# A change to a kernel

A Trainium2 kernel in raw Bass for eight cores. Each change is traced through the code before it is run; then its result is given, and at the end why.

## The inputs

From the reference program:

~~~python
kernel_name = 'mk_sandwich_d1_jaxref_1024_1348f0'
def setup_inputs(seed: int = 0):
    np.random.seed(seed)
    _w = jnp.asarray
    def _L0_attn_setup():
        import jax, jax.numpy as jnp
        import numpy as np
        H = 16
        D = 64
        W = 256
        def _sliding_window_attn(q, k, v, S):
            B = q.shape[0]
            C = S // W
            qc = q.reshape(B, H, C, W, D)
            def window(x):
                xp = jnp.pad(x, ((0, 0), (0, 0), (W, W), (0, 0)))
                xr = xp.reshape(B, H, C + 2, W, D)
                return jnp.concatenate([xr[:, :, i:i + C] for i in range(3)], axis=3)
            kc, vc = (window(k), window(v))
            i = jnp.arange(W)[:, None]
            j = jnp.arange(3 * W)[None, :]
            band = jnp.abs(j - W - i) <= W
            kpos = jnp.arange(C)[:, None, None] * W + (j - W)[None]
            valid = band[None] & (kpos >= 0) & (kpos < S)
            scores = jnp.einsum('bhcqd,bhckd->bhcqk', qc, kc)
            scores = jnp.where(valid[None, None], scores, -jnp.inf)
            probs = jax.nn.softmax(scores, axis=-1)
            out = jnp.einsum('bhcqk,bhckd->bhcqd', probs, vc)
            return out.reshape(B, H, S, D)
        key = jax.random.key(seed)
        ks = jax.random.split(key, 7)
        B, S, E = (2, 4096, 1024)
        init = lambda k, shape: jax.random.normal(k, shape, jnp.float32) * 0.02
        return {'hidden_states': jax.random.normal(ks[0], (B, S, E), jnp.float32), 'Wq': init(ks[1], (E, E)), 'bq': init(ks[2], (E,)), 'Wk': init(ks[3], (E, E)), 'bk': init(ks[4], (E,)), 'Wv': init(ks[5], (E, E)), 'bv': init(ks[6], (E,))}
    _L0_attn_in = _L0_attn_setup()
    def _L0_ffn_setup():
        import jax, jax.numpy as jnp
        import numpy as np
        HIDDEN = 1024
        INTER = 4096
        key = jax.random.key(seed)
        k1, k2, k3, k4, k5 = jax.random.split(key, 5)
        hidden_states = jax.random.normal(k1, (4, 2048, HIDDEN), dtype=jnp.float32)
        W1 = jax.random.normal(k2, (HIDDEN, INTER), dtype=jnp.float32) * (1.0 / np.sqrt(HIDDEN))
        b1 = jax.random.normal(k3, (INTER,), dtype=jnp.float32) * 0.02
        W2 = jax.random.normal(k4, (INTER, HIDDEN), dtype=jnp.float32) * (1.0 / np.sqrt(INTER))
        b2 = jax.random.normal(k5, (HIDDEN,), dtype=jnp.float32) * 0.02
        return {'hidden_states': hidden_states, 'W1': W1, 'b1': b1, 'W2': W2, 'b2': b2}
    _L0_ffn_in = _L0_ffn_setup()
    _d = {
        "L0_attn_hidden_states": _L0_attn_in["hidden_states"],
        "L0_attn_Wq": _L0_attn_in["Wq"],
        "L0_attn_bq": _L0_attn_in["bq"],
        "L0_attn_Wk": _L0_attn_in["Wk"],
        "L0_attn_bk": _L0_attn_in["bk"],
        "L0_attn_Wv": _L0_attn_in["Wv"],
        "L0_attn_bv": _L0_attn_in["bv"],
        "L0_ffn_W1": _L0_ffn_in["W1"],
        "L0_ffn_b1": _L0_ffn_in["b1"],
        "L0_ffn_W2": _L0_ffn_in["W2"],
        "L0_ffn_b2": _L0_ffn_in["b2"],
    }
    _x0 = _d["L0_attn_hidden_states"]
    _d["L0_attn_hidden_states"] = jax.random.normal(jax.random.fold_in(jax.random.key(seed), 1), (4, 8192, 1024), dtype=_x0.dtype)
    del _x0
    return _d
~~~

## The kernel

This version passes the check below. Parts that the changes do not touch are left out, as marked.

~~~python
import numpy as np
import ml_dtypes
import concourse.bass as bass
import concourse.mybir as mybir
from concourse.bass_utils import run_bass_kernel_spmd
F32 = mybir.dt.float32
BF16 = mybir.dt.bfloat16
AX = mybir.AxisListType.X
ALU = mybir.AluOpType
ACT = mybir.ActivationFunctionType
E = 1024
H = 16
D = 64
SEQ = 8192
TOK = 4096
HT = TOK + 512
NKT = HT // 128
NGRP = NKT // 4
NQUAD = TOK // 512
NU = NQUAD * 8
RING = 8
VRING = 12
VW = H * 65
EPS = 1e-5
INTER = 4096
NST = TOK // 512
ARENA = 16512
PAIR_OF = {3: 0, 4: 1, 2: 2, 7: 2, 0: 3, 5: 3, 1: 4, 6: 4}
PAIR_TILES = {0: (3,), 1: (4,), 2: (2, 7), 3: (0, 5), 4: (1, 6)}
MASKED = {0: (384, 512, 0), 1: (0, 128, 128), 2: (256, 512, 0), 3: (0, 256, 0), 4: (128, 384, 0)}
def q_range(t):
    return max(0, t - 4), min(3, t)
def q_tiles(g):
    return [q for q in range(4 * g - 2, 4 * g + 2) if 0 <= q < 4 * NQUAD]
def ring_runs(tile, n):
    out = []
    done = 0
    while done < n:
        slot = (tile + done) % RING
        run = min(n - done, RING - slot)
        out.append((done * 128, slot * 128, run * 128))
        done += run
    return out
def halves(name):
    return [("pj", name, 0), ("pj", name, 1)]
def kq(g, c):
    return halves(("k", g, c)) + (halves(("q", g, c)) if q_tiles(g) else [])
def vee(g, half):
    return [p for t in range(4 * g, 4 * g + 4) for p in halves(("v", t, half))]
BATCHES = [(0, 2), (2, 2), (4, 2), (6, 2)] + [(4 * g, 4) for g in range(2, NGRP)]
BATCH_OF = {t: n for n, (t0, m) in enumerate(BATCHES) for t in range(t0, t0 + m)}
def norm(n):
    t0, m = BATCHES[n]
    tiles = range(t0, t0 + m)
    return ([(kind, t) for t in tiles for kind in ("l0", "l1")] + [("rs", n), ("nm", n)] +
            [(kind, t) for t in tiles for kind in ("ap", "tr")])
def turned(n):
    t0, m = BATCHES[n]
    return [("pt", t, half) for t in range(t0, t0 + m) for half in range(2)]
def prelude():
    return (norm(0) + turned(0) + norm(1) + turned(1) + norm(2) + kq(0, 0) + kq(0, 1) + turned(2) + norm(3) +
            kq(0, 2) + turned(3) + kq(1, 0) + kq(1, 1))
PREP = ("a0", "a1", "am", "ax", "b0", "b1", "bn", "st")
def slot_order():
    first, last = -7, 5 * (NU - 1) + 11
    extra = {s: [] for s in range(first, last)}
    def spread(parts, s0, s1):
        for i, part in enumerate(parts):
            extra[s0 + i * (s1 - s0) // len(parts)].append(part)
    spread(kq(1, 2) + vee(0, 0) + kq(0, 3) + kq(1, 3) + vee(1, 0), -7, 6)
    late = vee(0, 1) + vee(1, 1)
    parts = []
    for c in range(4, 8):
        parts += kq(0, c) + kq(1, c) + late[4 * (c - 4):4 * (c - 3)]
    spread(parts, 6, 25)
    spread(vee(2, 0) + vee(2, 1), 26, 43)
    for i in range(4):
# ... lines 78 to 128 left out
H_EARLY = [24, 25, 26, 27, 28, 29, 30, 31, 16, 17, 18, 19]
H_FIRST = H_EARLY + [20, 21, 22, 23] + [4 * k + i for k in (0, 2, 1, 3) for i in range(4)]
W2_FIRST = [4 * k + i for k in (0, 2, 1, 3, 4, 5, 6, 7) for i in range(4)]
def ffn_order():
    order = []
    for s in range(NST):
        if s > 0:
            order.append(("f1", s - 1, 3))
        for i, ci in enumerate(H_FIRST if s == 0 else range(32)):
            if i >= len(H_EARLY) or s > 0:
                order.append(("h", s, ci))
            if s > 0 and i == 1:
                order.append(("f2", s - 1, 3))
            if s + 1 < NST:
                k = i // 8
                if i % 8 == 0:
                    order.append(("ld", s + 1, k))
                if i % 8 == 3:
                    order += [(step, s + 1, k) for step in PREP[:4]]
                if i % 8 == 7:
                    order += [(step, s + 1, k) for step in PREP[4:]]
        if s + 1 < NST:
            order.append(("xt", s + 1))
# ... lines 152 to 156 left out
def build_program():
    nc = bass.Bass("TRN2", target_bir_lowering=False)
    x_d = nc.dram_tensor("x", [HT, E], F32, kind="ExternalInput")
    wk_d = nc.dram_tensor("wk", [8, 128, E], F32, kind="ExternalInput")
    wq_d = nc.dram_tensor("wq", [8, 128, E], F32, kind="ExternalInput")
    wv_d = nc.dram_tensor("wv", [2, 128, 4096], F32, kind="ExternalInput")
    w1_d = nc.dram_tensor("w1", [8, 128, 4096], F32, kind="ExternalInput")
    w2_d = nc.dram_tensor("w2", [8, 128, 4096], F32, kind="ExternalInput")
    bq_d = nc.dram_tensor("bq", [128, 8], F32, kind="ExternalInput")
    bk_d = nc.dram_tensor("bk", [128, 8], F32, kind="ExternalInput")
    b1_d = nc.dram_tensor("b1", [128, 32], F32, kind="ExternalInput")
    bv_d = nc.dram_tensor("bv", [128, E], F32, kind="ExternalInput")
    b2_d = nc.dram_tensor("b2", [128, E], F32, kind="ExternalInput")
    valid_d = nc.dram_tensor("valid", [128, 4], F32, kind="ExternalInput")
    masks_d = nc.dram_tensor("masks", [128, 512], BF16, kind="ExternalInput")
    ident_d = nc.dram_tensor("ident", [128, 128], BF16, kind="ExternalInput")
    o_d = nc.dram_tensor("o", [TOK, E], F32, kind="ExternalOutput")
    ctx_d = nc.dram_tensor("ctx", [TOK, E], F32, kind="Internal")
    x2_d = nc.dram_tensor("x2", [TOK, E], F32, kind="Internal")
    w1b_d = nc.dram_tensor("w1b", [8, 128, 4096], BF16, kind="Internal")
    w2b_d = nc.dram_tensor("w2b", [8, 128, 4096], BF16, kind="Internal")
    top = ARENA
    def place(name, shape, dtype, at=None):
        nonlocal top
        size = shape[1] * (4 if dtype == F32 else 2)
        if at is None:
            at = top
            top += (size + 31) // 32 * 32
        return nc.alloc_sbuf_tensor_at(name, shape, dtype, offset=at)
    ident = place("ident_sb", [128, 128], BF16)
    ones = place("ones_sb", [128, 128], BF16)
    masks = place("masks_sb", [128, 512], BF16)
    bk = place("bk_sb", [128, 8], F32)
    bq = place("bq_sb", [128, 8], F32)
    bqs = place("bqs_sb", [128, 8], F32)
    b1 = place("b1_sb", [128, 32], F32)
    b2 = place("b2_sb", [128, E], F32)
    valid = place("valid_sb", [128, 4], F32)
    eps = place("eps_sb", [128, 1], F32)
    st = place("st_sb", [128, 48], F32)
    mv = place("mv_sb", [128, 8], F32)
# ... lines 198 to 220 left out
    kT = place("kT_sb", [128, 8 * RING * 128], BF16, r2)
# ... lines 222 to 224 left out
    xe = [place(f"xe_sb{i}", [128, E], F32, r2 + 32768 + 4096 * i) for i in range(4)]
    v_sb = place("v_sb", [128, VRING * VW], BF16, r3)
    bv = place("bv_sb", [128, E], F32, r3 + 24960)
    mT = [place(f"mT_sb{i}", [128, 512], BF16, r3 + 29056 + 1024 * i) for i in range(2)]
    x_sb = [place(f"x_sb{i}", [128, E], F32, r4 + 4096 * i) for i in range(4)]
    xn = [place(f"xn_sb{i}", [128, E], BF16, r4 + 16384 + 2048 * i) for i in range(4)]
# ... lines 231 to 236 left out
    x2 = [place(f"x2_sb{i}", [128, E], F32, r4 + 4096 * i) for i in range(2)]
# ... lines 238 to 242 left out
    def x_of(t):
        return xe[t - 4] if 4 <= t < 8 else x_sb[t % 4]
    def h_of(ci):
        return hb[:, ci * 512:ci * 512 + 512] if ci < 16 else ha[:, (ci - 16) * 512:(ci - 15) * 512]
    def w2_of(ic):
        return w2a[:, ic * 1024:ic * 1024 + 1024] if ic < 24 else w2b[:, (ic - 24) * 1024:(ic - 23) * 1024]
    ps = nc.alloc_psum_tensor("ps", [128, 4096], F32)
    ps_S = ps[:, 0:1024]
# ... lines 251 to 255 left out
    sem = nc.alloc_semaphore
    s_const = sem("const_loaded")
# ... lines 258 to 260 left out
    s_set = sem("constants_set")
    s_x = [sem(f"x_loaded{i}") for i in range(4)]
    s_xe = [sem(f"x_early_loaded{i}") for i in range(4)]
    s_bv = sem("bv_loaded")
    s_b2 = sem("b2_loaded")
    s_ln = sem("ln1_stats")
    s_mv = sem("ln1_meanvar")
    s_lv = sem("ln1_log")
    s_rs = sem("ln1_rstd")
    s_nm = sem("ln1_nmr")
    s_ap = sem("ln1_applied")
    s_xt = [[sem(f"xnT_written{b}_{i}") for i in range(4)] for b in range(3)]
    s_pt = sem("x_turned")
    s_ta = sem("xnT_written_by_scalar")
    s_tv = sem("xnT_written_by_vector")
    s_pj = sem("pj_filled")
    s_ja = sem("pj_emptied_by_scalar")
    s_jv = sem("pj_emptied_by_vector")
    s_one = sem("v_edge_done")
    s_S = sem("scores_filled")
    s_mx = sem("scores_maxed")
    s_neg = sem("negmax")
# ... lines 283 to 295 left out
    s_x2 = [sem(f"x2_loaded{i}") for i in range(2)]
# ... lines 297 to 322 left out
    use, filled, emptied = {}, {}, {}
# ... lines 324 to 346 left out
    def pair_no(u, p):
        return 5 * u + p + 1
    def prep_no(s, k):
        return 4 * s + k
    def turned_x(g):
        return [(s_ta, 4 * g + 4), (s_tv, 4 * g + 4)] if g < 2 else [
            (s_xt[g % 3][i], 16 * (g // 3 + g % 3 // 2)) for i in range(4)]
    def turn_view(t, half):
        g, i = divmod(t, 4)
        return xnT[g][:].rearrange("p (c t) -> p c t", c=8)[:, 4 * half:4 * half + 4, 128 * i:128 * i + 128]
    def turn_bank(t, half):
        n = t % 2 * 2 + half
        return ps[:, 512 * n:512 * n + 512]
    def x_loaded(t):
        return (s_xe[t - 4], 16) if 4 <= t < 8 else (s_x[t % 4], 16 * max(1, t // 4))
    def tensor_program(pe):
        pe.wait_ge(s_const, 16 * 6)
        pe.wait_ge(s_set, 5)
        for it in order:
            kind = it[0]
            if kind == "S":
                u, p = it[1], it[2]
                g, j = divmod(u, 8)
                pe.wait_ge(*emptied[("k", g + 1, j)])
                pe.wait_ge(*emptied[("q", g + 1, j)])
                if p < 4:
                    work = [(4 * g + p, run) for run in ring_runs(4 * g + p, 4)]
                else:
                    work = [(4 * g + i, (128 * i, (4 * g + i + 4) % RING * 128, 128)) for i in range(4)]
                first = True
# ... lines 377 to 387 left out
                mm.then_inc(s_S, 1)
            elif kind == "pt":
                t, half = it[1], it[2]
                if t >= 2:
                    pe.wait_ge(s_tv if half else s_ta, t - 1)
                pe.wait_ge(s_ap, t + 1)
                for c in range(4):
                    mm = pe.matmul(turn_bank(t, half)[:, 128 * c:128 * c + 128],
                                   xn[t % 4][:, 512 * half + 128 * c:512 * half + 128 * c + 128], ident[:],
                                   start=True, stop=True)
                mm.then_inc(s_pt, 1)
            elif kind == "mT":
                u = it[1]
                n = use[it]
                pe.wait_ge(*emptied[user[n - 2]])
                for i in range(4):
                    mm = pe.matmul(ps_J[n % 2][:, 128 * i:128 * i + 128],
# ... lines 405 to 408 left out
            elif kind == "T":
                u, p = it[1], it[2]
                g, j = divmod(u, 8)
                pe.wait_ge(*emptied[("mT", u)])
                for hd in range(2):
                    rows = slice(64 * hd, 64 * hd + 64)
                    mm = pe.matmul(ps_T[:, 512 * hd:512 * hd + 512], ones[rows, :], mT[u % 2][rows, :],
                                   start=True, stop=False)
                    if hd == 0 and pair_no(u, p) > 1:
                        mm._wait_ge(s_ex, pair_no(u, p) - 1)
                for t in PAIR_TILES[p]:
                    a, b = q_range(t)
                    ks = (j * RING + (4 * g + t) % RING) * 128
                    qs = (j * RING + (4 * g + a) % RING) * 128
                    for hd in range(2):
                        rows = slice(64 * hd, 64 * hd + 64)
                        mm = pe.matmul(ps_T[:, 512 * hd + 128 * a:512 * hd + 128 * (b + 1)],
                                       kT[rows, ks:ks + 128], qT[rows, qs:qs + 128 * (b + 1 - a)],
                                       start=False, stop=(t == PAIR_TILES[p][-1]))
                mm.then_inc(s_T, 1)
            elif kind == "PV":
                u, k = it[1], it[2]
                g, j = divmod(u, 8)
                hd, qi = divmod(k, 4)
                head = 2 * j + hd
                if k == 0:
                    pe.wait_ge(*emptied[("v", 4 * g + 7, 1 if j >= 4 else 0)])
                    if g in (0, 2, NQUAD - 1) and j % 4 == 0:
                        pe.wait_ge(s_one, {0: 2, 2: 6, NQUAD - 1: 10}[g] + j // 2)
                if qi == 0 and u > 0:
                    pe.wait_ge(s_cx, 2 * u + hd - 1)
                for d in range(5):
                    t = qi + d
                    col = (2 * PAIR_OF[t] + hd) * 512 + 128 * qi
                    vs = (4 * g + t) % VRING * VW + 65 * head
                    mm = pe.matmul(ps_V[hd][:, 65 * qi:65 * qi + 65], pT[u % 2][:, col:col + 128],
                                   v_sb[:, vs:vs + 65], start=(d == 0), stop=(d == 4))
                    if d == 0 and k == 0:
                        mm._wait_ge(s_mk, 5 * (u + 1))
                mm.then_inc(s_PV, 1)
            elif kind == "pj":
# ... lines 450 to 475 left out
                for e8 in range(4 * half, 4 * half + 4):
# ... lines 477 to 481 left out
                    else:
                        w = wk if name[0] == "k" else wq
                        c = name[2]
                        qts = q_tiles(g)
                        a, m = (0, 512) if name[0] == "k" else ((qts[0] - 4 * g + 2) * 128, 128 * len(qts))
                        mm = pe.matmul(out[:, 0:m], w[:, c * 1024 + e8 * 128:c * 1024 + e8 * 128 + 128],
                                       xnT[g % 3][:, e8 * 512 + a:e8 * 512 + a + m],
                                       start=(e8 == 0), stop=(e8 == 7))
                    if e8 == 0 and n >= 2:
                        mm._wait_ge(*emptied[user[n - 2]])
                if half == 1:
                    mm.then_inc(s_pj, 1)
# ... lines 494 to 532 left out
    def vector_program(v):
# ... lines 534 to 538 left out
        def prepare(it):
            kind, s, k = it
            n = prep_no(s, k)
            xt = x2[n % 2]
            if kind == "a0":
                v.bn_stats(pst[:, 0:6], cl[:, 0:512])._wait_ge(s_cl, 16 * (n + 1)).then_inc(s_p1, 1)
            elif kind == "a1":
                v.bn_stats(pst[:, 6:12], cl[:, 512:1024])._wait_ge(s_cl, 16 * (n + 1)).then_inc(s_p1, 1)
                v.bn_aggr(pmv[:, 0:2], pst[:, 0:12])._wait_ge(s_p1, 4 * n + 2).then_inc(s_p2, 1)
            elif kind == "am":
                v.scalar_tensor_tensor(nma[:, n:n + 1], pmv[:, 0:1], -1.0, prs[:, 0:1],
                                       op0=ALU.mult, op1=ALU.mult)._wait_ge(s_p4, 2 * n + 1).then_inc(s_p5, 1)
            elif kind == "ax":
                v.wait_ge(s_x2[n % 2], 16 * (n // 2 + 1))
                v.scalar_tensor_tensor(xt[:], cl[:], prs[:, 0:1], xt[:],
                                       op0=ALU.mult, op1=ALU.add)._wait_ge(s_p4, 2 * n + 1).then_inc(s_xa, 1)
            elif kind == "b0":
                v.bn_stats(pst[:, 12:18], xt[:, 0:512])._wait_ge(s_xa, n + 1).then_inc(s_p1, 1)
            elif kind == "b1":
                v.bn_stats(pst[:, 18:24], xt[:, 512:1024])._wait_ge(s_xa, n + 1).then_inc(s_p1, 1)
                v.bn_aggr(pmv[:, 2:4], pst[:, 12:24])._wait_ge(s_p1, 4 * n + 4).then_inc(s_p2, 1)
            elif kind == "bn":
                v.scalar_tensor_tensor(pnm[:, 1:2], pmv[:, 2:3], -1.0, prs[:, 1:2],
                                       op0=ALU.mult, op1=ALU.mult)._wait_ge(s_p4, 2 * n + 2).then_inc(s_p5, 1)
        for it in order:
            kind = it[0]
            if kind == "l0":
                t = it[1]
                i = t % 4
                if t >= 4:
                    v.wait_ge(s_mv, t - 3)
                v.bn_stats(st[:, 12 * i:12 * i + 6], x_of(t)[:, 0:512])._wait_ge(*x_loaded(t)).then_inc(s_ln, 1)
            elif kind == "l1":
                t = it[1]
                i = t % 4
                v.bn_stats(st[:, 12 * i + 6:12 * i + 12], x_of(t)[:, 512:1024])._wait_ge(*x_loaded(t)).then_inc(s_ln, 1)
                if t >= 4:
                    v.wait_ge(s_ap, t - 3)
                v.bn_aggr(mv[:, 2 * i:2 * i + 2], st[:, 12 * i:12 * i + 12])._wait_ge(
                    s_ln, 2 * t + 2).then_inc(s_mv, 1)
            elif kind == "nm":
                n = it[1]
                t0, m = BATCHES[n]
                i = t0 % 4
                v.scalar_tensor_tensor(nm[:, i:i + m], mv[:].rearrange("p (i two) -> p i two", two=2)[:, i:i + m, 0],
                                       -1.0, rs[:, i:i + m], op0=ALU.mult, op1=ALU.mult)._wait_ge(
                    s_rs, n + 1).then_inc(s_nm, 1)
                if n == 2:
                    v.tensor_scalar_mul(bqs[:], bq[:], 0.125)._wait_ge(s_const, 16 * 6).then_inc(s_set, 1)
            elif kind == "pt" and it[2] == 1:
                t = it[1]
                v.tensor_copy(turn_view(t, 1), turn_bank(t, 1).rearrange("p (c t) -> p c t", c=4))._wait_ge(
                    s_pt, 2 * t + 2).then_inc(s_tv, 1)
            elif kind == "S":
                u, p = it[1], it[2]
                nb = neg[:, 24 * (u % 2):24 * (u % 2) + 24]
                if p < 4:
                    v.reduce_max(nb[:, 2 * p:2 * p + 2], ps_S.rearrange("p (h k) -> p h k", h=2),
                                 axis=AX, negate=True)._wait_ge(s_S, pair_no(u, p)).then_inc(s_mx, 1)
                else:
                    v.reduce_max(nb[:, 8:16].rearrange("p (q h) -> p h q", h=2),
                                 ps_S.rearrange("p (h q k) -> p h q k", h=2, q=4),
                                 axis=AX, negate=True)._wait_ge(s_S, pair_no(u, p)).then_inc(s_mx, 1)
                    v.tensor_tensor(nb[:, 16:24], nb[:, 0:8], nb[:, 8:16], op=ALU.min)._wait_ge(
                        s_mx, pair_no(u, p)).then_inc(s_neg, 1)
                    view = mh[u % 2][:].rearrange("p (q h c) -> p q h c", q=4, h=2)
# ... lines 605 to 608 left out
            elif kind == "PV" and it[2] % 4 == 3:
# ... lines 610 to 618 left out
                v.tensor_tensor(cx[u % 3][:].rearrange("p (q d) -> p q d", d=128)[:, :, 64 * hd:64 * hd + 64],
                                pv[:, :, 0:64], r4_.unsqueeze(2).to_broadcast([128, 4, 64]),
                                op=ALU.mult)._wait_ge(s_rl, n + 1).then_inc(s_cx, 1)
            elif kind == "pj" and it[2] == 1 and it[1][0] == "v":
                name = it[1]
                t, hv = name[1], name[2]
                if t == 0 and hv == 0:
                    v.wait_ge(s_bv, 16)
                slot = v_sb[:, t % VRING * VW:t % VRING * VW + VW]
                v.tensor_tensor(slot[:, 520 * hv:520 * hv + 520].rearrange("p (h d) -> p h d", d=65)[:, :, 0:64],
                                ps_J[use[name] % 2].rearrange("p (h d) -> p h d", d=64),
                                bv[:, 512 * hv:512 * hv + 512].rearrange("p (h d) -> p h d", d=64),
                                op=ALU.add)._wait_ge(s_pj, filled[name]).then_inc(s_jv, 1)
                part = slot[:, 520 * hv:520 * hv + 520]
                if t in (0, 1, NKT - 2, NKT - 1):
                    i = t if t < 2 else t - NKT + 4
                    v.tensor_scalar(part, part, valid[:, i:i + 1], None, op0=ALU.mult)._wait_ge(
                        s_jv, emptied[name][1]).then_inc(s_one, 1)
                if t in (VRING, VRING + 1):
                    v.memset(part.rearrange("p (h d) -> p h d", d=65)[:, :, 64:65], 1.0).then_inc(s_one, 1)
            elif kind in PREP:
                prepare(it)
        v.wait_ge(s_PV, 8 * NU)
# ... lines 642 to 669 left out
    def scalar_program(a):
        a.wait_ge(s_set, 2)
        def prepare(it):
            kind, s, k = it
            n = prep_no(s, k)
            if kind in ("a1", "b1"):
                i = 0 if kind == "a1" else 1
                m = 2 * n + i
                a.activation(plv[:, i:i + 1], pmv[:, 2 * i + 1:2 * i + 2], ACT.Ln, bias=eps[:, 0:1])._wait_ge(
                    s_p2, m + 1).then_inc(s_p3, 1)
                a.activation(prs[:, i:i + 1], plv[:, i:i + 1], ACT.Exp, scale=-0.5)._wait_ge(
                    s_p3, m + 1).then_inc(s_p4, 1)
            elif kind == "bn":
                if s > 1:
                    a.wait_ge(s_x2t, 64 * s)
                a.activation(xn2[k][:], x2[n % 2][:], ACT.Identity, bias=pnm[:, 1:2], scale=prs[:, 1:2])._wait_ge(
                    s_p5, 2 * n + 2).then_inc(s_xb, 1)
        for it in order:
            kind = it[0]
            if kind == "rs":
                n = it[1]
                t0, m = BATCHES[n]
                i = t0 % 4
                a.activation(lv[:, i:i + m], mv[:].rearrange("p (i two) -> p i two", two=2)[:, i:i + m, 1], ACT.Ln,
                             bias=eps[:, 0:1])._wait_ge(s_mv, t0 + m).then_inc(s_lv, 1)
                a.activation(rs[:, i:i + m], lv[:, i:i + m], ACT.Exp, scale=-0.5)._wait_ge(
                    s_lv, n + 1).then_inc(s_rs, 1)
            elif kind == "ap":
                t = it[1]
                i = t % 4
                if 4 <= t < 12:
                    a.wait_ge(s_pt, 2 * (t - 4) + 2)
                elif t >= 12:
                    a.wait_ge(*turned_x(t // 4 - 1)[i])
                a.activation(xn[i][:], x_of(t)[:], ACT.Identity, bias=nm[:, i:i + 1], scale=rs[:, i:i + 1])._wait_ge(
                    s_nm, BATCH_OF[t] + 1).then_inc(s_ap, 1)
            elif kind == "pt" and it[2] == 0:
                t = it[1]
                a.copy(turn_view(t, 0), turn_bank(t, 0).rearrange("p (c t) -> p c t", c=4))._wait_ge(
                    s_pt, 2 * t + 1).then_inc(s_ta, 1)
            elif kind == "mT":
                u = it[1]
                a.copy(mT[u % 2][:], ps_J[use[it] % 2])._wait_ge(s_pj, filled[it]).then_inc(s_ja, 1)
# ... lines 713 to 718 left out
            elif kind == "pj" and it[2] == 1 and it[1][0] in ("k", "q"):
                name = it[1]
                g, c = name[1], name[2]
                out = ps_J[use[name] % 2]
                if name == ("k", 0, 0):
                    a.wait_ge(s_const, 16 * 6)
                    a.wait_ge(s_set, 6)
                if name[0] == "k":
                    ks = (c * RING + 4 * g % RING) * 128
                    a.activation(kT[:, ks:ks + 512], out, ACT.Identity, bias=bk[:, c:c + 1])._wait_ge(
                        s_pj, filled[name]).then_inc(s_ja, 1)
                else:
                    qts = q_tiles(g)
# ... lines 732 to 761 left out
    def pool_program(g):
        def load_kq(c):
            g.dma_start(wk[:, 1024 * c:1024 * c + 1024], wk_d[c, :, :]).then_inc(s_wk[c], 16)
            g.dma_start(wq[:, 1024 * c:1024 * c + 1024], wq_d[c, :, :]).then_inc(s_wq[c], 16)
        def load_v(c):
            g.dma_start(wv[:, 4096 * c:4096 * c + 4096], wv_d[c, :, :]).then_inc(s_wv[c], 16)
        load_kq(0)
        for i in range(4):
            g.wait_ge(s_x[i], 16)
        load_kq(1)
        load_kq(2)
        for i in range(4):
            g.wait_ge(s_xe[i], 16)
        load_v(0)
        load_kq(3)
        load_kq(4)
        load_v(1)
        for c in range(5, 8):
            load_kq(c)
        g.wait_ge(s_const, 16 * 6)
        w1_free = [("k", 8, 3), ("k", 8, 7), ("q", 8, 3), ("q", 8, 7), ("v", NKT - 1, 0), ("v", NKT - 1, 1),
                   ("q", 6, 7), ("q", 7, 7)]
        w2_free = {0: 59, 2: 59, 1: 63, 3: 63}
# ... lines 785 to 812 left out
            g.wait_ge(s_cd[i], 16 * ((NU - 1 - i) // 3 + 1))
        g.dma_start(w2a[:, 20480:24576], w2b_d[5, :, :]).then_inc(s_w2[5], 16)
    def sync_program(sp):
        for t in range(4):
            sp.dma_start(x_sb[t][:], x_d[128 * t:128 * t + 128, :]).then_inc(s_x[t], 16)
        for dst, src in ((bk, bk_d), (bq, bq_d), (ident, ident_d), (masks, masks_d), (b1, b1_d), (valid, valid_d)):
            sp.dma_start(dst[:], src[:, :]).then_inc(s_const, 16)
        for t in range(4, 8):
            sp.dma_start(xe[t - 4][:], x_d[128 * t:128 * t + 128, :]).then_inc(s_xe[t - 4], 16)
        def load(s, k):
            n = prep_no(s, k)
            if n == 0:
                sp.wait_ge(s_ap, NKT)
                for g in range(NGRP - 3, NGRP):
                    for need in turned_x(g):
                        sp.wait_ge(*need)
            if n >= 2:
                sp.wait_ge(s_xs[n % 2], 16 * (n // 2))
                sp.wait_ge(s_xb, n - 1)
            sp.dma_start(x2[n % 2][:], x_d[256 + 128 * n:384 + 128 * n, :]).then_inc(s_x2[n % 2], 16)
            if k == 0:
                for u in range(8 * s + 5, 8 * s + 8):
                    sp.wait_ge(s_cd[u % 3], 16 * (u // 3 + 1))
            if n >= 1:
                sp.wait_ge(s_xa, n)
            sp.dma_start(cl[:], ctx_d[128 * n:128 * n + 128, :]).then_inc(s_cl, 16)
        def save(s, k):
            n = prep_no(s, k)
            sp.dma_start(x2_d[128 * n:128 * n + 128, :], x2[n % 2][:])._wait_ge(s_xa, n + 1).then_inc(s_xs[n % 2], 16)
        def turn(s, k):
            n = prep_no(s, k)
            sp.dma_start_transpose(x2T[:].rearrange("p (c t) -> p c t", c=8)[:, :, 128 * k:128 * k + 128],
                                   xn2[k][:])._wait_ge(s_xb, n + 1).then_inc(s_x2t, 16)
        for it in order:
            kind = it[0]
            if kind == "tr":
                t = it[1]
                i, g = t % 4, t // 4
                if i == 0 and g >= 3:
                    sp.wait_ge(s_pj, max(filled[("q", g - 3, 7)], filled[("v", 4 * (g - 3) + 3, 1)]))
                if t >= 8:
                    sp.dma_start_transpose(
                        xnT[g % 3][:].rearrange("p (c t) -> p c t", c=8)[:, :, 128 * i:128 * i + 128],
                        xn[i][:])._wait_ge(s_ap, t + 1).then_inc(s_xt[g % 3][i], 16)
                if t < 4:
                    sp.dma_start(x_sb[i][:], x_d[128 * t + 1024:128 * t + 1152, :])._wait_ge(
                        s_ap, t + 1).then_inc(s_x[i], 16)
                elif t == 7:
                    sp.dma_start(bv[:], bv_d[:, :]).then_inc(s_bv, 16)
                elif 8 <= t < NKT - 4:
                    sp.dma_start(x_sb[i][:], x_d[128 * t + 512:128 * t + 640, :]).then_inc(s_x[i], 16)
                if t == 11:
                    sp.dma_start(b2[:], b2_d[:, :]).then_inc(s_b2, 16)
            elif kind == "PV" and it[2] == 7:
                u = it[1]
# ... lines 868 to 908 left out
_NC_CACHE = {}
def _get_nc():
    if "nc" not in _NC_CACHE:
        _NC_CACHE["nc"] = build_program()
    return _NC_CACHE["nc"]
def _blocks(w, n_out):
    rows, cols = w.shape
    return np.ascontiguousarray(
        w.reshape(rows // 128, 128, cols // n_out, n_out).transpose(2, 1, 0, 3).reshape(cols // n_out, 128, -1))
def kernel(L0_attn_hidden_states, L0_attn_Wq, L0_attn_bq, L0_attn_Wk, L0_attn_bk,
# ... lines 919 to 932 left out
    ident = np.eye(128, dtype=ml_dtypes.bfloat16)
    low = np.tril(np.ones((128, 128), np.float32))
    masks = np.concatenate([low, low.T, low, low.T], axis=1).astype(ml_dtypes.bfloat16)
    in_maps = []
    for c in range(8):
        b, h = c // 2, c % 2
        xs = np.zeros((HT, E), np.float32)
        valid = np.ones((128, 4), np.float32)
        if h == 0:
            xs[256:] = x[b, 0:HT - 256]
            valid[:, 0:2] = 0.0
        else:
            xs[:HT - 256] = x[b, SEQ - (HT - 256):SEQ]
            valid[:, 2:4] = 0.0
        in_maps.append({
            "x": xs, "wq": wq_l, "wk": wk_l, "wv": wv_l, "w1": w1_l, "w2": w2_l,
            "bq": bq_l, "bk": bk_l, "bv": bv_l, "b1": b1_l, "b2": b2_l,
            "valid": valid, "masks": masks, "ident": ident,
        })
    nc = _get_nc()
    res = run_bass_kernel_spmd(nc, in_maps, core_ids=list(range(8)))
    out = np.empty((4, SEQ, E), np.float32)
    for c in range(8):
        b, h = c // 2, c % 2
        out[b, h * 4096:(h + 1) * 4096] = np.asarray(res.results[c]["o"], np.float32)
    return out
~~~

## The check

Each version is built for the chip and then run in the instruction-level simulator with its race detector on. The run must end, and the outputs must be finite and agree with the reference within bounds. A version can fail by a data race, a semaphore race, a deadlock, NaN or inf, wrong values, a read of memory that it has not written, or a refusal by the build. The simulator fills memory that was never written with NaN and refuses most reads of bytes that still belong to an earlier tile. The race detector takes semaphore waits and drains, with what follows from them, as order. Queue order serves between TensorE's matmuls and transposes, except in the row-tile case below; on another engine it does not order a compute instruction's write after an earlier compute instruction's read, whatever the distance. It also counts as data races, when nothing orders them, two engines on one PSUM bank and 32-partition quadrant, reads included; two matmuls from different row tiles of one tiling mode into one bank and quadrant; and two Pool instructions in which different Q7 cores both read or both write the same 16 partitions, the cores being counted from each operand's start partition. A wait on an engine's compute instruction covers its earlier compute instructions. Most reads of SBUF or PSUM bytes last written under another tensor's name are refused, padding included.

## Change 1, to the kernel above

~~~diff
--- before.py
+++ after.py
@@ -13,8 +13,9 @@
 D = 64
 SEQ = 8192
 TOK = 4096
-HT = TOK + 512
-NKT = HT // 128
+HT = TOK + 256
+FIRST = 2
+NKT = FIRST + HT // 128
 NGRP = NKT // 4
 NQUAD = TOK // 512
 NU = NQUAD * 8
@@ -30,6 +31,8 @@
 MASKED = {0: (384, 512, 0), 1: (0, 128, 128), 2: (256, 512, 0), 3: (0, 256, 0), 4: (128, 384, 0)}
 def q_range(t):
     return max(0, t - 4), min(3, t)
+def first_key(g, i):
+    return max(i, FIRST - 4 * g)
 def q_tiles(g):
     return [q for q in range(4 * g - 2, 4 * g + 2) if 0 <= q < 4 * NQUAD]
 def ring_runs(tile, n):
@@ -41,13 +44,15 @@
         out.append((done * 128, slot * 128, run * 128))
         done += run
     return out
+def tiles_of(g):
+    return range(max(FIRST, 4 * g), 4 * g + 4)
 def halves(name):
     return [("pj", name, 0), ("pj", name, 1)]
 def kq(g, c):
     return halves(("k", g, c)) + (halves(("q", g, c)) if q_tiles(g) else [])
 def vee(g, half):
-    return [p for t in range(4 * g, 4 * g + 4) for p in halves(("v", t, half))]
-BATCHES = [(0, 2), (2, 2), (4, 2), (6, 2)] + [(4 * g, 4) for g in range(2, NGRP)]
+    return [p for t in tiles_of(g) for p in halves(("v", t, half))]
+BATCHES = [(2, 2), (4, 2), (6, 2)] + [(4 * g, 4) for g in range(2, NGRP)]
 BATCH_OF = {t: n for n, (t0, m) in enumerate(BATCHES) for t in range(t0, t0 + m)}
 def norm(n):
     t0, m = BATCHES[n]
@@ -58,8 +63,8 @@
     t0, m = BATCHES[n]
     return [("pt", t, half) for t in range(t0, t0 + m) for half in range(2)]
 def prelude():
-    return (norm(0) + turned(0) + norm(1) + turned(1) + norm(2) + kq(0, 0) + kq(0, 1) + turned(2) + norm(3) +
-            kq(0, 2) + turned(3) + kq(1, 0) + kq(1, 1))
+    return (norm(0) + turned(0) + norm(1) + kq(0, 0) + kq(0, 1) + turned(1) + norm(2) +
+            kq(0, 2) + turned(2) + kq(1, 0) + kq(1, 1))
 PREP = ("a0", "a1", "am", "ax", "b0", "b1", "bn", "st")
 def slot_order():
     first, last = -7, 5 * (NU - 1) + 11
@@ -71,7 +76,7 @@
     late = vee(0, 1) + vee(1, 1)
     parts = []
     for c in range(4, 8):
-        parts += kq(0, c) + kq(1, c) + late[4 * (c - 4):4 * (c - 3)]
+        parts += kq(0, c) + kq(1, c) + late[len(late) * (c - 4) // 8 * 2:len(late) * (c - 3) // 8 * 2]
     spread(parts, 6, 25)
     spread(vee(2, 0) + vee(2, 1), 26, 43)
     for i in range(4):
@@ -139,13 +144,14 @@
                 order.append(("h", s, ci))
             if s > 0 and i == 1:
                 order.append(("f2", s - 1, 3))
-            if s + 1 < NST:
-                k = i // 8
-                if i % 8 == 0:
+            step_of, m = (i - len(H_EARLY), 5) if s == 0 else (i, 8)
+            if s + 1 < NST and step_of >= 0:
+                k, r = divmod(step_of, m)
+                if r == 0:
                     order.append(("ld", s + 1, k))
-                if i % 8 == 3:
+                if r == m // 2:
                     order += [(step, s + 1, k) for step in PREP[:4]]
-                if i % 8 == 7:
+                if r == m - 1:
                     order += [(step, s + 1, k) for step in PREP[4:]]
         if s + 1 < NST:
             order.append(("xt", s + 1))
@@ -167,7 +173,6 @@
     b1_d = nc.dram_tensor("b1", [128, 32], F32, kind="ExternalInput")
     bv_d = nc.dram_tensor("bv", [128, E], F32, kind="ExternalInput")
     b2_d = nc.dram_tensor("b2", [128, E], F32, kind="ExternalInput")
-    valid_d = nc.dram_tensor("valid", [128, 4], F32, kind="ExternalInput")
     masks_d = nc.dram_tensor("masks", [128, 512], BF16, kind="ExternalInput")
     ident_d = nc.dram_tensor("ident", [128, 128], BF16, kind="ExternalInput")
     o_d = nc.dram_tensor("o", [TOK, E], F32, kind="ExternalOutput")
@@ -191,7 +196,6 @@
     bqs = place("bqs_sb", [128, 8], F32)
     b1 = place("b1_sb", [128, 32], F32)
     b2 = place("b2_sb", [128, E], F32)
-    valid = place("valid_sb", [128, 4], F32)
     eps = place("eps_sb", [128, 1], F32)
     st = place("st_sb", [128, 48], F32)
     mv = place("mv_sb", [128, 8], F32)
@@ -276,7 +280,6 @@
     s_pj = sem("pj_filled")
     s_ja = sem("pj_emptied_by_scalar")
     s_jv = sem("pj_emptied_by_vector")
-    s_one = sem("v_edge_done")
     s_S = sem("scores_filled")
     s_mx = sem("scores_maxed")
     s_neg = sem("negmax")
@@ -349,7 +352,7 @@
     def prep_no(s, k):
         return 4 * s + k
     def turned_x(g):
-        return [(s_ta, 4 * g + 4), (s_tv, 4 * g + 4)] if g < 2 else [
+        return [(s_ta, 4 * g + 2), (s_tv, 4 * g + 2)] if g < 2 else [
             (s_xt[g % 3][i], 16 * (g // 3 + g % 3 // 2)) for i in range(4)]
     def turn_view(t, half):
         g, i = divmod(t, 4)
@@ -358,9 +361,11 @@
         n = t % 2 * 2 + half
         return ps[:, 512 * n:512 * n + 512]
     def x_loaded(t):
-        return (s_xe[t - 4], 16) if 4 <= t < 8 else (s_x[t % 4], 16 * max(1, t // 4))
+        if 4 <= t < 8:
+            return s_xe[t - 4], 16
+        return s_x[t % 4], 16 * max(1, t // 4 - (1 if t % 4 < FIRST else 0))
     def tensor_program(pe):
-        pe.wait_ge(s_const, 16 * 6)
+        pe.wait_ge(s_const, 16 * 5)
         pe.wait_ge(s_set, 5)
         for it in order:
             kind = it[0]
@@ -370,7 +375,8 @@
                 pe.wait_ge(*emptied[("k", g + 1, j)])
                 pe.wait_ge(*emptied[("q", g + 1, j)])
                 if p < 4:
-                    work = [(4 * g + p, run) for run in ring_runs(4 * g + p, 4)]
+                    skip = first_key(g, p) - p
+                    work = [(4 * g + p, run) for run in ring_runs(4 * g + p + skip, 4 - skip)]
                 else:
                     work = [(4 * g + i, (128 * i, (4 * g + i + 4) % RING * 128, 128)) for i in range(4)]
                 first = True
@@ -388,9 +394,9 @@
                 mm.then_inc(s_S, 1)
             elif kind == "pt":
                 t, half = it[1], it[2]
-                if t >= 2:
-                    pe.wait_ge(s_tv if half else s_ta, t - 1)
-                pe.wait_ge(s_ap, t + 1)
+                if t >= 4:
+                    pe.wait_ge(s_tv if half else s_ta, t - 3)
+                pe.wait_ge(s_ap, t - 1)
                 for c in range(4):
                     mm = pe.matmul(turn_bank(t, half)[:, 128 * c:128 * c + 128],
                                    xn[t % 4][:, 512 * half + 128 * c:512 * half + 128 * c + 128], ident[:],
@@ -416,7 +422,8 @@
                                    start=True, stop=False)
                     if hd == 0 and pair_no(u, p) > 1:
                         mm._wait_ge(s_ex, pair_no(u, p) - 1)
-                for t in PAIR_TILES[p]:
+                tiles = [t for t in PAIR_TILES[p] if 4 * g + t >= FIRST]
+                for t in tiles:
                     a, b = q_range(t)
                     ks = (j * RING + (4 * g + t) % RING) * 128
                     qs = (j * RING + (4 * g + a) % RING) * 128
@@ -424,7 +431,7 @@
                         rows = slice(64 * hd, 64 * hd + 64)
                         mm = pe.matmul(ps_T[:, 512 * hd + 128 * a:512 * hd + 128 * (b + 1)],
                                        kT[rows, ks:ks + 128], qT[rows, qs:qs + 128 * (b + 1 - a)],
-                                       start=False, stop=(t == PAIR_TILES[p][-1]))
+                                       start=False, stop=(t == tiles[-1]))
                 mm.then_inc(s_T, 1)
             elif kind == "PV":
                 u, k = it[1], it[2]
@@ -433,17 +440,15 @@
                 head = 2 * j + hd
                 if k == 0:
                     pe.wait_ge(*emptied[("v", 4 * g + 7, 1 if j >= 4 else 0)])
-                    if g in (0, 2, NQUAD - 1) and j % 4 == 0:
-                        pe.wait_ge(s_one, {0: 2, 2: 6, NQUAD - 1: 10}[g] + j // 2)
                 if qi == 0 and u > 0:
                     pe.wait_ge(s_cx, 2 * u + hd - 1)
-                for d in range(5):
-                    t = qi + d
+                first = first_key(g, qi)
+                for t in range(first, qi + 5):
                     col = (2 * PAIR_OF[t] + hd) * 512 + 128 * qi
                     vs = (4 * g + t) % VRING * VW + 65 * head
                     mm = pe.matmul(ps_V[hd][:, 65 * qi:65 * qi + 65], pT[u % 2][:, col:col + 128],
-                                   v_sb[:, vs:vs + 65], start=(d == 0), stop=(d == 4))
-                    if d == 0 and k == 0:
+                                   v_sb[:, vs:vs + 65], start=(t == first), stop=(t == qi + 4))
+                    if t == first and k == 0:
                         mm._wait_ge(s_mk, 5 * (u + 1))
                 mm.then_inc(s_PV, 1)
             elif kind == "pj":
@@ -483,7 +488,8 @@
                         w = wk if name[0] == "k" else wq
                         c = name[2]
                         qts = q_tiles(g)
-                        a, m = (0, 512) if name[0] == "k" else ((qts[0] - 4 * g + 2) * 128, 128 * len(qts))
+                        a = (qts[0] - 4 * g + 2) * 128 if name[0] == "q" else (tiles_of(g)[0] - 4 * g) * 128
+                        m = 128 * len(qts if name[0] == "q" else tiles_of(g))
                         mm = pe.matmul(out[:, 0:m], w[:, c * 1024 + e8 * 128:c * 1024 + e8 * 128 + 128],
                                        xnT[g % 3][:, e8 * 512 + a:e8 * 512 + a + m],
                                        start=(e8 == 0), stop=(e8 == 7))
@@ -565,17 +571,17 @@
             if kind == "l0":
                 t = it[1]
                 i = t % 4
-                if t >= 4:
-                    v.wait_ge(s_mv, t - 3)
+                if t >= 6:
+                    v.wait_ge(s_mv, t - 5)
                 v.bn_stats(st[:, 12 * i:12 * i + 6], x_of(t)[:, 0:512])._wait_ge(*x_loaded(t)).then_inc(s_ln, 1)
             elif kind == "l1":
                 t = it[1]
                 i = t % 4
                 v.bn_stats(st[:, 12 * i + 6:12 * i + 12], x_of(t)[:, 512:1024])._wait_ge(*x_loaded(t)).then_inc(s_ln, 1)
-                if t >= 4:
-                    v.wait_ge(s_ap, t - 3)
+                if t >= 6:
+                    v.wait_ge(s_ap, t - 5)
                 v.bn_aggr(mv[:, 2 * i:2 * i + 2], st[:, 12 * i:12 * i + 12])._wait_ge(
-                    s_ln, 2 * t + 2).then_inc(s_mv, 1)
+                    s_ln, 2 * t - 2).then_inc(s_mv, 1)
             elif kind == "nm":
                 n = it[1]
                 t0, m = BATCHES[n]
@@ -583,17 +589,19 @@
                 v.scalar_tensor_tensor(nm[:, i:i + m], mv[:].rearrange("p (i two) -> p i two", two=2)[:, i:i + m, 0],
                                        -1.0, rs[:, i:i + m], op0=ALU.mult, op1=ALU.mult)._wait_ge(
                     s_rs, n + 1).then_inc(s_nm, 1)
-                if n == 2:
-                    v.tensor_scalar_mul(bqs[:], bq[:], 0.125)._wait_ge(s_const, 16 * 6).then_inc(s_set, 1)
+                if n == 1:
+                    v.tensor_scalar_mul(bqs[:], bq[:], 0.125)._wait_ge(s_const, 16 * 5).then_inc(s_set, 1)
             elif kind == "pt" and it[2] == 1:
                 t = it[1]
                 v.tensor_copy(turn_view(t, 1), turn_bank(t, 1).rearrange("p (c t) -> p c t", c=4))._wait_ge(
-                    s_pt, 2 * t + 2).then_inc(s_tv, 1)
+                    s_pt, 2 * t - 2).then_inc(s_tv, 1)
             elif kind == "S":
                 u, p = it[1], it[2]
+                g = u // 8
                 nb = neg[:, 24 * (u % 2):24 * (u % 2) + 24]
                 if p < 4:
-                    v.reduce_max(nb[:, 2 * p:2 * p + 2], ps_S.rearrange("p (h k) -> p h k", h=2),
+                    n = 128 * (4 - first_key(g, p) + p)
+                    v.reduce_max(nb[:, 2 * p:2 * p + 2], ps_S.rearrange("p (h k) -> p h k", h=2)[:, :, 0:n],
                                  axis=AX, negate=True)._wait_ge(s_S, pair_no(u, p)).then_inc(s_mx, 1)
                 else:
                     v.reduce_max(nb[:, 8:16].rearrange("p (q h) -> p h q", h=2),
@@ -629,13 +637,6 @@
                                 ps_J[use[name] % 2].rearrange("p (h d) -> p h d", d=64),
                                 bv[:, 512 * hv:512 * hv + 512].rearrange("p (h d) -> p h d", d=64),
                                 op=ALU.add)._wait_ge(s_pj, filled[name]).then_inc(s_jv, 1)
-                part = slot[:, 520 * hv:520 * hv + 520]
-                if t in (0, 1, NKT - 2, NKT - 1):
-                    i = t if t < 2 else t - NKT + 4
-                    v.tensor_scalar(part, part, valid[:, i:i + 1], None, op0=ALU.mult)._wait_ge(
-                        s_jv, emptied[name][1]).then_inc(s_one, 1)
-                if t in (VRING, VRING + 1):
-                    v.memset(part.rearrange("p (h d) -> p h d", d=65)[:, :, 64:65], 1.0).then_inc(s_one, 1)
             elif kind in PREP:
                 prepare(it)
         v.wait_ge(s_PV, 8 * NU)
@@ -691,14 +692,14 @@
                 t0, m = BATCHES[n]
                 i = t0 % 4
                 a.activation(lv[:, i:i + m], mv[:].rearrange("p (i two) -> p i two", two=2)[:, i:i + m, 1], ACT.Ln,
-                             bias=eps[:, 0:1])._wait_ge(s_mv, t0 + m).then_inc(s_lv, 1)
+                             bias=eps[:, 0:1])._wait_ge(s_mv, t0 + m - 2).then_inc(s_lv, 1)
                 a.activation(rs[:, i:i + m], lv[:, i:i + m], ACT.Exp, scale=-0.5)._wait_ge(
                     s_lv, n + 1).then_inc(s_rs, 1)
             elif kind == "ap":
                 t = it[1]
                 i = t % 4
-                if 4 <= t < 12:
-                    a.wait_ge(s_pt, 2 * (t - 4) + 2)
+                if 6 <= t < 12:
+                    a.wait_ge(s_pt, 2 * (t - 4) - 2)
                 elif t >= 12:
                     a.wait_ge(*turned_x(t // 4 - 1)[i])
                 a.activation(xn[i][:], x_of(t)[:], ACT.Identity, bias=nm[:, i:i + 1], scale=rs[:, i:i + 1])._wait_ge(
@@ -706,7 +707,7 @@
             elif kind == "pt" and it[2] == 0:
                 t = it[1]
                 a.copy(turn_view(t, 0), turn_bank(t, 0).rearrange("p (c t) -> p c t", c=4))._wait_ge(
-                    s_pt, 2 * t + 1).then_inc(s_ta, 1)
+                    s_pt, 2 * t - 3).then_inc(s_ta, 1)
             elif kind == "mT":
                 u = it[1]
                 a.copy(mT[u % 2][:], ps_J[use[it] % 2])._wait_ge(s_pj, filled[it]).then_inc(s_ja, 1)
@@ -721,11 +722,12 @@
                 g, c = name[1], name[2]
                 out = ps_J[use[name] % 2]
                 if name == ("k", 0, 0):
-                    a.wait_ge(s_const, 16 * 6)
+                    a.wait_ge(s_const, 16 * 5)
                     a.wait_ge(s_set, 6)
                 if name[0] == "k":
-                    ks = (c * RING + 4 * g % RING) * 128
-                    a.activation(kT[:, ks:ks + 512], out, ACT.Identity, bias=bk[:, c:c + 1])._wait_ge(
+                    t0, m = tiles_of(g)[0], 128 * len(tiles_of(g))
+                    ks = (c * RING + t0 % RING) * 128
+                    a.activation(kT[:, ks:ks + m], out[:, 0:m], ACT.Identity, bias=bk[:, c:c + 1])._wait_ge(
                         s_pj, filled[name]).then_inc(s_ja, 1)
                 else:
                     qts = q_tiles(g)
@@ -766,7 +768,7 @@
         def load_v(c):
             g.dma_start(wv[:, 4096 * c:4096 * c + 4096], wv_d[c, :, :]).then_inc(s_wv[c], 16)
         load_kq(0)
-        for i in range(4):
+        for i in range(2, 4):
             g.wait_ge(s_x[i], 16)
         load_kq(1)
         load_kq(2)
@@ -778,7 +780,7 @@
         load_v(1)
         for c in range(5, 8):
             load_kq(c)
-        g.wait_ge(s_const, 16 * 6)
+        g.wait_ge(s_const, 16 * 5)
         w1_free = [("k", 8, 3), ("k", 8, 7), ("q", 8, 3), ("q", 8, 7), ("v", NKT - 1, 0), ("v", NKT - 1, 1),
                    ("q", 6, 7), ("q", 7, 7)]
         w2_free = {0: 59, 2: 59, 1: 63, 3: 63}
@@ -813,23 +815,25 @@
             g.wait_ge(s_cd[i], 16 * ((NU - 1 - i) // 3 + 1))
         g.dma_start(w2a[:, 20480:24576], w2b_d[5, :, :]).then_inc(s_w2[5], 16)
     def sync_program(sp):
-        for t in range(4):
-            sp.dma_start(x_sb[t][:], x_d[128 * t:128 * t + 128, :]).then_inc(s_x[t], 16)
-        for dst, src in ((bk, bk_d), (bq, bq_d), (ident, ident_d), (masks, masks_d), (b1, b1_d), (valid, valid_d)):
+        def load_x(t):
+            sp.dma_start(x_of(t)[:], x_d[128 * (t - FIRST):128 * (t - FIRST) + 128, :]).then_inc(x_loaded(t)[0], 16)
+        for t in range(FIRST, 4):
+            load_x(t)
+        for dst, src in ((bk, bk_d), (bq, bq_d), (ident, ident_d), (masks, masks_d), (b1, b1_d)):
             sp.dma_start(dst[:], src[:, :]).then_inc(s_const, 16)
-        for t in range(4, 8):
-            sp.dma_start(xe[t - 4][:], x_d[128 * t:128 * t + 128, :]).then_inc(s_xe[t - 4], 16)
+        for t in range(4, 10):
+            load_x(t)
         def load(s, k):
             n = prep_no(s, k)
             if n == 0:
-                sp.wait_ge(s_ap, NKT)
+                sp.wait_ge(s_ap, NKT - FIRST)
                 for g in range(NGRP - 3, NGRP):
                     for need in turned_x(g):
                         sp.wait_ge(*need)
             if n >= 2:
                 sp.wait_ge(s_xs[n % 2], 16 * (n // 2))
                 sp.wait_ge(s_xb, n - 1)
-            sp.dma_start(x2[n % 2][:], x_d[256 + 128 * n:384 + 128 * n, :]).then_inc(s_x2[n % 2], 16)
+            sp.dma_start(x2[n % 2][:], x_d[128 * n:128 * n + 128, :]).then_inc(s_x2[n % 2], 16)
             if k == 0:
                 for u in range(8 * s + 5, 8 * s + 8):
                     sp.wait_ge(s_cd[u % 3], 16 * (u // 3 + 1))
@@ -853,14 +857,14 @@
                 if t >= 8:
                     sp.dma_start_transpose(
                         xnT[g % 3][:].rearrange("p (c t) -> p c t", c=8)[:, :, 128 * i:128 * i + 128],
-                        xn[i][:])._wait_ge(s_ap, t + 1).then_inc(s_xt[g % 3][i], 16)
+                        xn[i][:])._wait_ge(s_ap, t - 1).then_inc(s_xt[g % 3][i], 16)
                 if t < 4:
-                    sp.dma_start(x_sb[i][:], x_d[128 * t + 1024:128 * t + 1152, :])._wait_ge(
-                        s_ap, t + 1).then_inc(s_x[i], 16)
+                    sp.wait_ge(s_ap, t - 1)
+                    load_x(t + 8)
                 elif t == 7:
                     sp.dma_start(bv[:], bv_d[:, :]).then_inc(s_bv, 16)
                 elif 8 <= t < NKT - 4:
-                    sp.dma_start(x_sb[i][:], x_d[128 * t + 512:128 * t + 640, :]).then_inc(s_x[i], 16)
+                    load_x(t + 4)
                 if t == 11:
                     sp.dma_start(b2[:], b2_d[:, :]).then_inc(s_b2, 16)
             elif kind == "PV" and it[2] == 7:
@@ -936,23 +940,17 @@
     in_maps = []
     for c in range(8):
         b, h = c // 2, c % 2
-        xs = np.zeros((HT, E), np.float32)
-        valid = np.ones((128, 4), np.float32)
-        if h == 0:
-            xs[256:] = x[b, 0:HT - 256]
-            valid[:, 0:2] = 0.0
-        else:
-            xs[:HT - 256] = x[b, SEQ - (HT - 256):SEQ]
-            valid[:, 2:4] = 0.0
+        xs = np.ascontiguousarray(x[b, :HT] if h == 0 else x[b, SEQ - HT:][::-1])
         in_maps.append({
             "x": xs, "wq": wq_l, "wk": wk_l, "wv": wv_l, "w1": w1_l, "w2": w2_l,
             "bq": bq_l, "bk": bk_l, "bv": bv_l, "b1": b1_l, "b2": b2_l,
-            "valid": valid, "masks": masks, "ident": ident,
+            "masks": masks, "ident": ident,
         })
     nc = _get_nc()
     res = run_bass_kernel_spmd(nc, in_maps, core_ids=list(range(8)))
     out = np.empty((4, SEQ, E), np.float32)
     for c in range(8):
         b, h = c // 2, c % 2
-        out[b, h * 4096:(h + 1) * 4096] = np.asarray(res.results[c]["o"], np.float32)
+        o = np.asarray(res.results[c]["o"], np.float32)
+        out[b, h * TOK:(h + 1) * TOK] = o if h == 0 else o[::-1]
     return out
~~~

### Trace

1. Hunks in order.
 - Constants: `HT` 4608→4352, `FIRST = 2`, `NKT = 2 + 34 = 36` (unchanged), `NGRP` 9. Tiles 0 and 1 vanish.
 - `first_key`, `tiles_of`, `vee`, `BATCHES`, `prelude`, and the `late` slices in `slot_order`.
 - `ffn_order`: cadence of `ld`/PREP.
 - `valid_d`, `valid`, `s_one` removed; `s_const` target 96→80.
 - `turned_x`, `x_loaded`; counts on `s_ap`, `s_ta`, `s_tv`, `s_pt`, `s_ln`, `s_mv`.
 - S, T, PV and K/Q projection skip tiles 0 and 1 (`ps_S`, `ps_T`, `ps_V`, `ps_J`, `kT`).
 - Vector: V edge scaling and memset dropped; `bqs` moves to batch 1.
 - Sync: `load_x`, with tiles 8 and 9 loaded at the start.
 - Host: core h=1 gets a reversed sequence.

2. Geometry. Tile t holds tokens 128(t-2). Query tile q uses key tiles q..q+4, tokens 128(q-2) to 128(q+2)+127. The last key tile is 35: rows 128*33 to 4351, the end of `x_d`. For h=1 the last 4352 tokens are reversed, and the output is reversed back. The band |i-j|<=256 is symmetric, and no operation depends on direction otherwise. The far edge holds real tokens, so no validity factor is needed there. `x2` rows move from 256+128n to 128n, matching the lost 256-row padding.

3. Are any waits short or unreachable in the layer norm? Tile 2 is the first, so its counts are: `s_ln` 2t-2=2, `s_mv` 1, `s_ap` t-1=1, `s_pt` 2t-3=1 and 2t-2=2.
 - `l0` at t=6: `s_mv` 1, tile 2's aggregate, which last read `st` slot 2. Tiles 4 and 5 use slots 0 and 1 for the first time.
 - `l1` at t=6 waits `s_ap` 1; at t=11 it waits 6, tile 7's apply. That covers reuse of `mv`, `nm` and `rs`.
 - `rs`: `t0 + m - 2` is 2, 4, 6, then 10 for batch (8,4).
 - `ap`: t=6 waits `s_pt` 2 (both halves of tile 2); t=11 waits 12 (tile 7). Each count exists earlier in order.
 - PE `pt`: t=4 waits `s_tv`/`s_ta` 1, tile 2, the previous user of its bank; t=7 waits 4, tile 5. These agree.

4. `x_loaded`. Slots 2 and 3: tile 2 at 16, tile 10 at 32, tile 14 at 48. Slots 0 and 1: tile 8 at 16*max(1,2-1)=16, tile 12 at 32. Issues: 2, 3, 4..9 at the start; `tr` 2 and 3 wait `s_ap` 1 and 2 and load 10 and 11; `tr` 8..31 load 12..35. In the last group the transpose of the same `tr` carries `_wait_ge(s_ap, t - 1)` on sync ahead of `load_x(t + 4)`, so the old tile has been read. `x_sb[0]` and `x_sb[1]` have no earlier reader. `load(0)` waits 34 applies, exactly the number made.

5. `s_const` now has five DMAs, 80. Printed waits in tensor, vector, scalar and pool all ask 80. Left-out lines could hold another wait; none is visible.

6. Can `bqs`'s sixth `s_set` increment stand in for one of the five that PE awaits? In the new prelude vector runs `turned(0)`'s copies before `nm` of batch 1. Those copies wait for `s_pt`, which PE raises after `pe.wait_ge(s_set, 5)`. The sixth therefore follows the fifth. Scalar's wait for 6 at `("k",0,0)` comes after batch 1's `rs`, so no cycle forms.

7. Prelude. `kq(0,0)` precedes `turned(1)` and needs group 0: `turned_x(0)` is (2,2), reached by tiles 2 and 3. `turned_x(1)` is 6, tiles 2..7. Projections read `xnT[0]` columns 256..511 for both k and q (a=256, m=256), both written. `kT` gets slots 2 and 3 from `out[:, 0:256]`, width matching. For g=8 the q range gives a=0, m=256, and k gives 512 columns.

8. Do the changed spreads put a projection behind the S that needs it? First list: 28→24 parts over 13 slots; an old index i>=8 becomes i-4, and (i-4)/24 <= i/28 for i<=28, so none moves later. `kq(1,2)` still ends in slot -6. Second list: `late` has 12 parts, slices 0:2, 2:6, 6:8, 8:12, complete and in pairs; 44 parts over 19. `("q",1,4)` half 1 is index 7, 7*19//44=3, slot 9, one later than before. Slots start at -7 and units are spaced five apart by the printed `last`, so S of unit 4 would be no earlier than slot 13. c=5 ends in 13, c=6 in 18, c=7 in 22 (needs 18, 23, 28). The last V part stays in slot 24. The exact placement of S is left out, but the bound suffices.

9. S for g=0. p=0: skip 2, `ring_runs(2, 2)` gives one run, columns 0..255; `reduce_max` takes n=128*(4-2+0)=256. p=1: 384 both. p=2, p=3 and all g>0: 512. No stale PSUM is read. p=4 uses keys 4..7, all present.

10. T for g=0. Pair 3 keeps tile 5, pair 4 keeps tile 6, so `tiles` is never empty. Columns of tiles 0 and 1 then hold only the `ones` product, the negated max: written, finite, and exp of it is moderate since scores are small. PV does not read them: qi=0 takes t=2..4, qi=1 2..5, qi=2 2..6, qi=3 3..7. Flags `start` at `first` and `stop` at qi+4 are right; the `s_mk` wait stays on k=0's first matmul.

11. V without the edge block. Is the ones column still set? The old `part` scaling read column 64 of slots 0 and 1 before any printed memset, so setup must have written it. It is no longer zeroed, so the restoring memset at tiles 12 and 13 is not needed. The waits lost are on `s_one` alone; `emptied[("v", 4g+7, half)]` on `s_jv` covers every remaining V write.

12. `ffn_order`, s=0: i=12..31 gives step_of 0..19, m=5, k=0..3, with `ld` at r=0 and PREP at r=2 and 4. For s>0: r=0, 4, 7. Every k is emitted once, in the old relative order, so `s_xa`, `s_xs` and `s_xb` chains hold. `xn2` at s=1 is rewritten later than before.

13. Removing `valid` lowers addresses by 32 bytes, preserving 32-byte alignment, which the Trainium skill requires for the transpose's SBUF side. Space shrinks.

14. Could left-out `slot_order` lines name batches by number? `BATCHES` shifted by one for groups from 2 on. Lines 78 to 128 are not shown, so this stays open and is not counted as a fault.

15. Weighing. No printed line leads to a failure. The riskiest new access is the early load of tiles 8 and 9 with `s_x` values one lower, closed by `16 * max(1, t // 4 - (1 if t % 4 < FIRST else 0))`. The remaining doubt is unseen numbering. The forecast is a pass.

Verdict before the run: it passes the check (chance of passing: 83 in 100).

### Result

The version failed with a data race.

~~~text
RaceCondition: Single-core race (core 0)
READ(bv_sb_84) without proper synchronization with prior op WRITE(bv_sb_84) that updates bv_loaded to 16, but this READ only waited on bv_loaded >= 0. The prior op is SDMA packets on HWDGE queue of SP (qSPDynamicHW) engines 0,1,2,3,4,5,6,7,8,9,10,11,12,13,14,15 (#15 on engine 0).
Prior Instruction I-133 :  SP DMACopy out=[dt.float32@bv_sb_84_set:[[1024, 128], [1, 1024]]] in=[dt.float32@bv_set:[[1024, 128], [1, 1024]]] queue=qSPDynamicHW mode=Copy oob_is_err=True cce_op=AluOpType.bypass single_packet=False ant_dge_precooked=True  update:S[bv_loaded]+=16
Current Instruction I-14859 : DVE TensorTensor wait:S[pj_filled]>=14 out=[dt.bfloat16@v_sb_83_set+2080:[[12480, 128], [65, 8], [1, 64]]] in=[dt.float32@ps_set+3584:[[4096, 128], [1, 512]], dt.float32@bv_sb_84_set:[[1024, 128], [1, 512]]] op=AluOpType.add  update:S[pj_emptied_by_vector]++1
~~~

## Trying a fix

The DVE TensorTensor at I-14859 reads `bv_sb` while it has waited for `bv_loaded` >= 0 only; the SP DMACopy I-133 writes `bv_sb` and raises `bv_loaded` to 16. The output offset 2080 is 2 * `VW` (2 * 1040) with half 0, so this is the V projection of tile 2. In the vector program the only wait on `s_bv` stands under `if t == 0 and hv == 0`. The change makes `vee` run over `tiles_of(g)`, which starts at `FIRST` = 2, so no V part has t == 0 and the wait is never issued. `vee(0, 0)` still comes first in its list, so tile 2, half 0 is the first reader of `bv`. The repair has to issue the wait there, before every V add on this in-order engine; naming `FIRST` in the condition does so. The other printed tests on tile numbers were shifted or concern tiles that exist.

~~~diff
--- before.py
+++ after.py
@@ -631,5 +631,5 @@
                 name = it[1]
                 t, hv = name[1], name[2]
-                if t == 0 and hv == 0:
+                if t == FIRST and hv == 0:
                     v.wait_ge(s_bv, 16)
                 slot = v_sb[:, t % VRING * VW:t % VRING * VW + VW]
~~~

Vector now waits for `bv_loaded` 16 before the add of tile 2, half 0, and every later V add follows it. The load is issued at `tr` of tile 7, inside `norm(2)` of the prelude, before any V part, and depends on no V result, so no deadlock should arise. No count or address changes. The first race may hide another, in left-out lines that name tiles or batches by number, or in the rearranged waits; that doubt remains. Chance of passing: 77 in 100.

The patched version passed the check.

The pass confirms that the `FIRST` guard restores the missing order, and no second race showed; the patched version was not run on a chip. The patch cures the fault and gives up no part of the change: the old version also waited once, before its first V add. One detail of the cause is false: `vee(0, 0)` does not come "first in its list", since the list begins `kq(1, 2) + vee(0, 0)`. It holds the first V parts.

## Why change 1 failed

A read of loaded data must be ordered after the load, here by a wait for the load's full count. The rule comes from the message, and the Trainium skill's DMA page agrees: landed data is known only by the full completion count of 16. Before the change, the one wait at tile 0, half 0 protected every V add behind it on vector; `_wait_ge(s_pj, filled[name])` orders the projection, not the load of `bv`. On a chip nothing would hold the add until `bv` arrives, so stale bias could enter V; whether timing would expose it is not run.

The trace in hindsight. No step visited `if t == 0 and hv == 0:`. Step 11 treated the V evacuation but looked only at the removed `part` block, and concluded "The waits lost are on `s_one` alone", which is false: the wait on `s_bv` is lost too. That assumed every surviving `wait_ge` would still be emitted, although step 1 had already written "Tiles 0 and 1 vanish". The guard is printed in the kernel a few lines above the removed `part` block, and the change does not touch it. Searching the kernel for tests on tile 0 or 1 would have found it; listing what first orders `bv` before its reader would have found the same gap. The patched version differs only in that guard.

Step 15's "No printed line leads to a failure" is false for the same reason. Two smaller slips did no harm. In step 8, "none moves later" is argued for old indices from 8 on, but index 2, the first half of `("q", 1, 2)`, moves from slot -7 to -6. In step 12, `xn2` is rewritten later only for k = 0 to 2; for k = 3 it stays at i = 31. Step 13's arithmetic holds: `valid_sb` took 16 bytes, padded to 32, and lowering an address by 32 keeps its 32-byte alignment. The counts of steps 3, 4 and 5 agree with the printed lines.

To carry over. When a change removes the first trips of a loop, check each wait guarded by a test on the loop index: a one-time wait tied to a dropped index is never issued, though its line is unchanged.
